# A change to a kernel

A Trainium2 kernel in raw Bass. Each change is traced through the code before it is run; then its result is given, and at the end why.

## The inputs

From the reference program:

~~~python
kernel_name = 'mk_gnn_resnorm_d2_gnn_r8_43d098'
~~~

The reference program's inputs, by name, type and shape:

~~~text
x: float32 [6250, 128]
src: int32 [100000]
dst: int32 [100000]
edge_attr_64: float32 [100000, 64]
edge_weight: float32 [100000]
L0_gnn_Wm: float32 [257, 128]
L0_gnn_bm: float32 [128]
L0_gnn_W1: float32 [256, 128]
L0_gnn_b1: float32 [128]
L0_gnn_W2: float32 [128, 128]
L0_gnn_b2: float32 [128]
L1_gnn_node_att_W: float32 [3, 128, 128]
L1_gnn_rel_att_W: float32 [3, 128, 128]
L1_gnn_rel_att_W1: float32 [3, 64, 128]
L1_gnn_rel_att_b1: float32 [3, 128]
L1_gnn_rel_att_W2: float32 [3, 128]
L1_gnn_rel_att_b2: float32 [3]
L1_gnn_node_fc_W: float32 [128, 128]
L1_gnn_node_fc_b: float32 [128]
L1_gnn_edge_fc_W: float32 [64, 64]
L1_gnn_edge_fc_b: float32 [64]
L1_gnn_out_fc_W: float32 [256, 128]
L1_gnn_out_fc_b: float32 [128]
L1_gnn_gate_W: float32 [128, 1]
L1_gnn_gate_b: float32 [1]
~~~

## The kernel

This version passes the check below. Parts that the changes do not touch are left out, as marked.

~~~python
from contextlib import ExitStack
import concourse.bass as bass
from concourse import mybir
F32 = mybir.dt.float32
I32 = mybir.dt.int32
BF16 = mybir.dt.bfloat16
F32R = mybir.dt.float32r
ALU = mybir.AluOpType
ACT = mybir.ActivationFunctionType
X = mybir.AxisListType.X
P = 128
N, E, D, DE, M = 6250, 100000, 128, 64, 3
NT = -(-E // P)
TC = -(-NT // P)
W = 32
JC = 8
JP = JC * P
GJ = 4
NG = 4
# ... lines 20 to 24 left out
NP = NBLK * P
ACCW = NP + W
# ... lines 27 to 32 left out
MAXIT = -(-(NT + -(-N // W)) // IJ)
# ... lines 34 to 41 left out
    def wait(self, n=None):
# ... lines 43 to 53 left out
def sems(nc, ctx, *names):
    return [ctx.enter_context(nc.semaphore(n)) for n in names]
def tensors(nc, ctx):
    def sb(name, shape, dt=F32):
        return ctx.enter_context(nc.sbuf_tensor(name, shape, dt))
    t = {}
    t["ident"] = sb("ident", [P, P])
    t["ones"] = sb("ones", [P, P])
    t["iota_w"] = sb("iota_w", [P, GJ, W])
# ... lines 63 to 68 left out
    t["hT"] = sb("hT", [P, ACCW])
    t["has_n"] = sb("has_n", [P, NBLK])
    t["gate_n"] = sb("gate_n", [P, NBLK])
    t["acc"] = sb("acc", [P, 4, ACCW])
    t["gate_col"] = sb("gate_col", [P, M, JP])
    t["att_col"] = sb("att_col", [P, JP])
    t["psum"] = [ctx.enter_context(nc.psum_tensor(f"bank{i}", [P, 512], F32)) for i in range(8)]
    return t
def region(nc, ctx, name, words):
    return Carve(ctx.enter_context(nc.sbuf_tensor(name, [P, words], F32))[:, :])
class Carve:
    def __init__(self, region):
        self.region, self.at = region, 0
    def __call__(self, cols, dt=F32, parts=P):
        words = cols if dt in (F32, I32) else -(-cols // 2)
        ap = self.region[0:parts, self.at:self.at + words]
        self.at += words
        assert self.at <= self.region.shape[1], self.at
        return ap if dt == F32 else ap.bitcast(dt)
def phase_tables(nc, t, i, d):
    with ExitStack() as ctx:
        (ld, ldw, cst, ch, stt, peS, peR, jr, peT, cpT, flat, back, pb, bcp, brow) = sems(
# ... lines 91 to 93 left out
        ldx = sems(nc, ctx, "a_x_even_loaded", "a_x_odd_loaded")
        bst = sems(nc, ctx, "a_b_even_stored", "a_b_odd_stored")
        ca = region(nc, ctx, "a_region", 12600)
# ... lines 97 to 101 left out
        accf = t["acc"][:, :, :].rearrange("p a b -> p (a b)")
# ... lines 103 to 115 left out
        zero = ca(M * P)
# ... lines 117 to 130 left out
        bank = t["psum"]
        ident, ones = t["ident"], t["ones"]
# ... lines 133 to 135 left out
        def _(pool):
            c = Count(pool, cst)
            c.add(nc.gpsimd.memset(ident[:, :], 0.0))
            c.add(nc.gpsimd.memset(ones[:, :], 1.0))
            c.wait()
            c.add(nc.gpsimd.affine_select(out=ident[:, :], in_=ident[:, :], compare_op=ALU.not_equal, fill=1.0,
# ... lines 142 to 146 left out
            c.add(nc.gpsimd.iota(t["iota_w"][:, :, :], [[0, GJ], [1, W]], base=0, channel_multiplier=0,
# ... lines 148 to 152 left out
            pool.wait_ge(ch, CH_TJ)
# ... lines 154 to 157 left out
        def _(sp):
# ... lines 159 to 169 left out
            sp.wait_ge(ch, CH_REC)
            sp.dma_start(d["tiles"].rearrange("(c p) w -> p c w", p=P), rec).then_inc(stt, 16)
            sp.dma_start(d["gates"][NT // IJ * IJ:TC * P, :], zero[0:TC * P - NT // IJ * IJ, :]).then_inc(flat, 16)
# ... lines 173 to 182 left out
            sp.wait_ge(ch, CH_FLAGS)
# ... lines 184 to 191 left out
            sp.wait_ge(ch, CH_BASE)
            sp.dma_start(d["base"].rearrange("(c p) -> c p", p=P), baseI).then_inc(back, 16)
            sp.wait_ge(back, 16)
# ... lines 195 to 200 left out
        def _(dve):
            c = Count(dve, ch)
# ... lines 203 to 226 left out
            c.add(nc.vector.memset(zero, 0.0))
# ... lines 228 to 242 left out
            c.link(nc.vector.scalar_tensor_tensor(base, tmp8, float(W), job[:, :, FIRST], ALU.mult, ALU.add))
            c.link(nc.vector.tensor_scalar(base, base, float(N), None, ALU.min))
            c.link(nc.vector.tensor_tensor(rel, job[:, :, DST:DST + P],
                                           base.unsqueeze(2).to_broadcast([P, JC, P]), ALU.subtract))
            c.link(nc.vector.tensor_scalar(valid, rel, 0.0, None, ALU.is_ge))
            c.link(nc.vector.scalar_tensor_tensor(valid, rel, float(W), valid, ALU.is_lt, ALU.mult))
# ... lines 249 to 258 left out
            assert c.n == CH_BASE
            for n, dst in enumerate((t["src_col"], t["rel_col"], t["end_col"])):
                for half in range(2):
                    dve.wait_ge(peT, 2 + 2 * n + half)
                    nc.vector.tensor_copy(dst[:, half * 512:half * 512 + 512],
                                          bank[2 + half][:, :]).then_inc(cpT, 1)
        @block.tensor
        def _(pe):
            pe.wait_ge(cst, 9)
            def product(c):
                pe.wait_ge(ldx[c % 2], 16 * (c // 2 + 1))
                if c:
                    pe.wait_ge(bcp, c)
                for b in range(CB):
                    o = bank[4 + b // 4][:, b % 4 * P:b % 4 * P + P]
                    last = nc.tensor.matmul(o, xr[c % 2][:, b * P:(b + 1) * P], ws, start=True, stop=True)
                last.then_inc(pb, 1)
            pe.wait_ge(ldw, 32)
            product(0)
            pe.wait_ge(ch, CH_KM)
            nc.tensor.matmul(bank[0][:, 0:TC], upper, km, start=True, stop=False)
            nc.tensor.matmul(bank[0][:, 0:TC], ones[:, :], kcum, start=False, stop=True)
            nc.tensor.matmul(bank[1][:, 0:1], ones[:, :], kall, start=True, stop=True).then_inc(peS, 1)
            pe.wait_ge(ch, CH_KM + 2)
            for k in range(TC):
                last = nc.tensor.matmul(bank[2 + k // 4][:, k % 4 * P:k % 4 * P + P],
                                        rec[:, k, START:START + 1].to_broadcast([P, P]), ident[:, :],
                                        start=True, stop=True)
            last.then_inc(peR, 1)
            for c in range(1, NCH):
                product(c)
            pe.wait_ge(ch, CH_FLAGS)
            nc.tensor.matmul(bank[0][0:JC, 0:P], base, ident[:, :], start=True, stop=True).then_inc(peT, 1)
            for n, field in enumerate((job[:, :, SRC:SRC + P], rel, relend)):
                for half in range(2):
                    if n:
                        pe.wait_ge(cpT, 2 * n - 1 + half)
                    for k in range(4):
                        last = nc.tensor.matmul(bank[2 + half][:, k * P:(k + 1) * P], field[:, half * 4 + k, :],
                                                ident[:, :], start=True, stop=True)
                    last.then_inc(peT, 1)
        @block.scalar
        def _(act):
            for c in range(NCH):
                act.wait_ge(pb, c + 1)
                if c >= 2:
                    act.wait_ge(bst[c % 2], 16 * (c // 2))
                nc.scalar.activation(bo[c % 2][:, 0:4 * P], bank[4][:, :], ACT.Copy)
                nc.scalar.activation(bo[c % 2][:, 4 * P:CN], bank[5][:, 0:CN - 4 * P], ACT.Copy).then_inc(bcp, 1)
CH_KM = 13
CH_REC = CH_KM + 3 + 1 + 5
CH_TJ = CH_REC + 2 + 2 + JC + 1
CH_FLAGS = CH_TJ + 12 + 5
CH_BASE = CH_FLAGS + 1
def group_bases(nc, t, eng_type, it, q):
    _, v = nc.values_load_multi_w_load_instructions(
        t["base_row"][0:1, bass.ds(it * IJ + q * GJ, GJ)], engines=[eng_type], min_val=0, max_val=N,
        skip_runtime_bounds_check_because="the table's entries are held to at most N when it is made")
    return v
def iterations(eng, t):
    return eng.value_load(t["nit"][0:1, 0:1], min_val=NT // IJ, max_val=MAXIT)
def gather_rows(nc, pool, t, table, idx, rows, idx_ready, slot_free, gathered, stored=None, ahead=False):
    nit = iterations(pool, t)
    def group(it, q):
        pool.wait_ge(idx_ready, it * NG + (q + 1))
        for sem, per in slot_free:
            pool.wait_ge(sem, it * (NG * per) + (q + 1) * per)
        if stored:
            pool.wait_ge(stored[q], it * 16 + 16)
        hold(pool)
        for j in range(GJ):
            s = q * GJ + j
            pool.indirect_dma_start(rows[:, s, :], None, table,
                                    bass.IndirectOffsetOnAxis(idx[:, s:s + 1], 0)).then_inc(gathered[q], 16)
    with pool.Fori(0, nit) as it:
        for q in range(NG):
            group(it, q)
    if ahead:
# ... lines 337 to 353 stand in the diff
        idx = ca(IJ, I32)
        rst = [ca(G4, BF16) for _ in range(NG)]
# ... lines 356 to 361 stand in the diff
        rt = [[ca(G4) for _ in range(M)] for _ in range(2)]
        gout = [cb(G4) for _ in range(2)]
        bf, b1, w2 = ca(M), ca(M), ca(M)
        w2m = ca(M * W)
        ww9 = cb(P, BF16)
        ones16 = cb(P, BF16)
        weT, w1, be = cb(2 * DE, parts=DE), cb(M * P, parts=DE), cb(1, parts=DE)
        start = cb(16)
        bank = t["psum"]
        p1b, p2b, p3b, tb, gb = bank[0:2], bank[2], bank[3], bank[4:7], bank[7]
        ident, ones = t["ident"], t["ones"]
        P3 = [p3b[:, h * 256:h * 256 + 256].rearrange("p (a j w) -> p a j w", a=2, j=GJ) for h in range(2)]
        block = ctx.enter_context(nc.Block())
        CREDIT = NG
# ... lines 376 to 382 stand in the diff
        def _(sp):
            sp.dma_start(weT[:, 0:DE], i["weT"]).then_inc(wld, 16)
            sp.dma_start(weT[:, DE:2 * DE], i["weT"]).then_inc(wld, 16)
            sp.dma_start(w1.rearrange("d (m f) -> d m f", m=M), i["w1"].rearrange("m d f -> d m f")).then_inc(wld, 16)
            sp.dma_start(be, i["be"]).then_inc(wld, 16)
            sp.dma_start(b1, i["b1T"]).then_inc(wld, 16)
            sp.dma_start(w2, i["w2T"]).then_inc(wld, 16)
            sp.wait_ge(zero, 2)
            sp.dma_start(ww9[0:9, :], d["ww9"]).then_inc(wld, 16)
            nit = iterations(sp, t)
            def load(it, q):
                s = q % NG
                at = (it * NG + q) * G4
                sp.wait_ge(scd, it * NG + (q + 1))
                hold(sp)
                sp.dma_start(rst[s], d["reset"][bass.ds(at, G4)].partition_broadcast(P)).then_inc(ld[s], 16)
                sp.wait_ge(p1, it * NG + (q + 1))
                hold(sp)
                sp.dma_start(w9[s][0:9, :], d["w9"][:, bass.ds(at, G4)]).then_inc(ld[s], 16)
                sp.wait_ge(es, it * NG + (q + 1))
                hold(sp)
                for half in range(2):
                    sp.dma_start(ea[s][half * DE:(half + 1) * DE, :],
                                 i["eaT"][bass.ds(it * NG + q, 1), :, :].rearrange("a d e -> (a d) e")
                                 ).then_inc(ld[s], 16)
            load(0, 0)
            load(0, 1)
            with sp.Fori(0, nit) as it:
                for q in range(NG):
                    load(it, q + 2)
                    sp.wait_ge(gc, it * NG + (q + 1 + CREDIT))
                    hold(sp)
                    store_gates(sp, d, gout[q % 2], it * NG + q, gst[q % 2])
            sp.wait_ge(wld, 7 * 16)
            sp.wait_ge(ld[1], nit * 64 + 64)
            hold(sp)
            for n in range(2):
                sp.wait_ge(gst[n], nit * 32 + 16)
            hold(sp)
        @block.tensor
        def _(pe):
            pe.wait_ge(wld, 7 * 16)
            nc.tensor.matmul(bank[0][:, 0:M * P], weT, w1, start=True, stop=True)
            for m in range(M):
                last = nc.tensor.matmul(bank[1][:, m:m + 1], w1[:, m * P:(m + 1) * P], be, start=True, stop=True)
            last.then_inc(pre, 1)
            pe.wait_ge(pre2, 1)
            nit = iterations(pe, t)
            def rows_in(it, q):
                s = q % NG
# ... lines 433 to 438 stand in the diff
                    last = nc.tensor.matmul(b[:, j * P:(j + 1) * P], rows[:, s * GJ + j, :], ident[:, :],
                                            start=False, stop=(j == GJ - 1))
                last.then_inc(p1, 1)
            def mlp(it, q):
                pe.wait_ge(es, it * NG + (q + 1 + CREDIT))
                for m in range(M):
                    if m < 2:
                        pe.wait_ge(ra, it * (2 * NG) + (2 * (q - 1 + CREDIT) + m + 1))
                    else:
                        pe.wait_ge(rd, it * NG + (q + CREDIT))
                    nc.tensor.matmul(tb[m][:, :], wfr[:, m * P:(m + 1) * P], ear[q % 2][:, :], start=True, stop=False)
                    nc.tensor.matmul(tb[m][:, :], wfr[:, (M + m) * P:(M + m + 1) * P], ear[q % 2][:, :],
                                     start=False, stop=True).then_inc(tm, 1)
            def rows_back(it, q):
                pe.wait_ge(scd, it * NG + (q + 1 + CREDIT))
                pe.wait_ge(st, it * NG + (q + CREDIT))
                for j in range(GJ):
                    last = nc.tensor.transpose(p2b[:, j * P:(j + 1) * P], scan[q % 2][:, j * P:(j + 1) * P],
                                               ident[:, :])
                last.then_inc(t2, 1)
            def dots(it, q):
                pe.wait_ge(ra, it * (2 * NG) + 2 * (q + 1 + CREDIT))
                pe.wait_ge(rd, it * NG + (q + 1 + CREDIT))
                pe.wait_ge(gc, it * NG + (q + CREDIT))
                for m in range(M):
                    last = nc.tensor.matmul(gb[m * W:(m + 1) * W, :], w2m[:, m * W:(m + 1) * W], rt[q % 2][m],
                                            start=True, stop=True)
                last.then_inc(dt, 1)
# ... lines 467 to 476 stand in the diff
            mlp(0, 0)
            rows_back(0, 0)
            with pe.Fori(0, nit) as it:
                for q in range(NG):
                    rows_in(it, q + 1)
                    mlp(it, q + 1)
# ... lines 483 to 488 stand in the diff
            act.wait_ge(zero, 2)
            def relus(it, q):
                for m in range(2):
                    act.wait_ge(tm, it * (3 * NG) + (3 * (q + CREDIT) + m + 1))
                    if m == 0:
                        act.wait_ge(dt, it * NG + (q - 2 + 1 + CREDIT))
# ... lines 495 to 501 stand in the diff
            with act.Fori(0, nit) as it:
# ... lines 503 to 514 stand in the diff
            c.add(nc.vector.memset(scan[(NG - 1) % 2], -BIG))
            nc.vector.memset(t["acc"][:, 0:2, :], 0.0).then_inc(zero, 1)
            c.add(nc.vector.memset(ww9, 0.0))
            c.add(nc.vector.memset(ones16, 1.0))
            c.add(nc.vector.memset(w2m, 0.0))
            for q in range(NG - 1):
                c.add(nc.vector.memset(w9[q], 0.0))
            c.wait()
            nc.vector.memset(w9[NG - 1], 0.0).then_inc(zero, 1)
            nc.vector.tensor_copy(idx, t["src_col"][:, 0:IJ]).then_inc(idxr, NG)
            dve.wait_ge(pre, 1)
            c.link(nc.vector.tensor_copy(wfr[:, 0:M * P], bank[0][:, 0:M * P]))
            c.add(nc.vector.tensor_copy(w2m.rearrange("p (m w) -> p m w", m=M)[:, :, 0], w2))
            c.link(nc.vector.tensor_tensor(wfr[:, M * P:2 * M * P], bank[0][:, 0:M * P],
                                           wfr[:, 0:M * P].bitcast(F32), ALU.subtract))
            nc.vector.tensor_tensor(bf, bank[1][:, 0:M], b1, ALU.add).then_inc(pre2, 1)
            c.wait()
            nit = iterations(dve, t)
            iota = t["iota_w"][:, :, :]
            def ahead(it, q):
                s = q % NG
                g = it * NG
                again = q // NG
                col = it * IJ + q * GJ
                dve.wait_ge(ld[s], it * 64 + 64 * (again + 1))
                dve.wait_ge(tm, it * (3 * NG) + 3 * (q - 2 + 1 + CREDIT))
                nc.vector.tensor_copy(ear[q % 2][:, :], ea[s]).then_inc(hp, 1)
                dve.wait_ge(hp, g + (q + 1))
                nc.vector.tensor_tensor(ear[q % 2][DE:P, :], ea[s][DE:P, :], ear[q % 2][DE:P, :].bitcast(F32),
                                        ALU.subtract).then_inc(es, 1)
                dve.wait_ge(p1, g + (q + 1 + CREDIT))
                dve.wait_ge(t2, g + (q - 2 + 1 + CREDIT))
                dve.wait_ge(scd, g + (q + CREDIT))
                nc.vector.tensor_tensor_scan(scan[q % 2], rst[s], p1b[q % 2][:, :],
                                             scan[(q + 1) % 2][:, G4 - 1:G4], ALU.add, ALU.max).then_inc(scd, 1)
                dve.wait_ge(ex, g + (q + 1))
                rel = t["end_col"][:, bass.ds(col, GJ)].unsqueeze(2).to_broadcast([P, GJ, W])
                nc.vector.tensor_tensor(ends[s].rearrange("p (j w) -> p j w", j=GJ), iota, rel,
                                        ALU.is_equal).then_inc(ehd, 1)
                nc.vector.tensor_tensor(ends16[s].rearrange("p (j w) -> p j w", j=GJ), iota, rel,
                                        ALU.is_equal).then_inc(ehd, 1)
                dve.wait_ge(gat[s], it * 64 + 64 * (again + 1))
                hold(dve)
                nc.vector.tensor_copy(idx[:, s * GJ:(s + 1) * GJ],
                                      t["src_col"][:, bass.ds(col + IJ, GJ)]).then_inc(idxr, 1)
                dve.wait_ge(tm, it * (3 * NG) + 3 * (q + 1 + CREDIT))
                dve.wait_ge(dt, g + (q - 2 + 1 + CREDIT))
                nc.vector.tensor_scalar(rt[q % 2][2], tb[2][:, :], bf[:, 2:3], 0.0, ALU.add,
                                        ALU.max).then_inc(rd, 1)
            ahead(0, 0)
            with dve.Fori(0, nit) as it:
                for q in range(NG):
                    ahead(it, q + 1)
                    dve.wait_ge(dt, it * NG + (q + 1 + CREDIT))
                    dve.wait_ge(gst[q % 2], it * 32 + (16 * (q // 2) + 16))
                    nc.vector.tensor_copy(gout[q % 2][0:M * W, :], gb[0:M * W, :]).then_inc(gc, 1)
def hold(eng):
    eng.nop(nofuse=True)
def store_gates(sp, d, src, g, sem):
    sp.dma_start(d["gates"][bass.ds(g * GJ, GJ), :].rearrange("t (m e) -> m t e", m=M),
                 src[0:M * W:W, :].rearrange("m (t e) -> m t e", t=GJ)).then_inc(sem, 16)
def phase_softmax(nc, t, i, d, gates):
    heads = M if gates else 1
    with ExitStack() as ctx:
        (ld, gat, sg, tr, fs, cl, req, giv, xr, xd, done, ws, wl, tr2, tr2c, ch) = sems(
            nc, ctx, *[("c_" if gates else "e_") + n for n in (
                "loaded", "gathered", "sigmoid", "transposed", "flat_stored",
                "chunks_loaded", "carry_asked", "carry_given", "exp_asked", "exp_done", "head_done",
                "weights_stored",
                "weights_loaded", "back_transposed", "back_copied", "chain")])
        ca = region(nc, ctx, "c_region" if gates else "e_region", 11400)
        valid, keep, stop = ca(FLAT), ca(FLAT), ca(FLAT)
        never, reset, go = ca(FLAT), ca(FLAT), ca(FLAT)
        v, f, b, e = ca(FLAT), ca(FLAT), ca(FLAT), ca(FLAT)
        mins = ca(3)
        minrow = [ca(P, parts=1) for _ in range(3)]
        row = ca(P, parts=1)
        crow = ca(P + 1, parts=1)
        ccol = ca(1)
# ... lines 594 to 596 left out
        if gates:
            cb = Carve(t["acc"][:, 2:4, :].rearrange("p a b -> p (a b)"))
# ... lines 599 to 604 left out
        bank = t["psum"]
        ident, ones = t["ident"], t["ones"]
# ... lines 607 to 652 left out
        def _(pe):
            if not gates:
                for k in range(JC):
                    last = nc.tensor.transpose(bank[2 + k // 4][:, k % 4 * P:k % 4 * P + P],
                                               t["att_col"][:, k * P:(k + 1) * P], ident[:, :])
                last.then_inc(tr, 1)
            n = 0
            for k in (1, 2) if gates else (0, 1, 2):
                n += 1
                pe.wait_ge(req, n)
                nc.tensor.matmul(bank[0][0:1, 0:P], mins[:, k:k + 1], ident[:, :], start=True, stop=True
                                 ).then_inc(giv, 1)
            for m in range(heads):
                for last_state, off in (fwd, bwd) if gates else (fwd, bwd, fwd, bwd):
                    n += 1
                    pe.wait_ge(req, n)
                    nc.tensor.matmul(bank[0][0:1, 0:P], last_state, ident[:, :], start=True, stop=True
# ... lines 670 to 675 left out
            for m in range(heads):
                for half in range(2):
                    if m:
                        pe.wait_ge(tr2c, 2 * m - 1 + half)
                    for k in range(4):
                        last = nc.tensor.transpose(bank[2 + half][:, k * P:(k + 1) * P],
                                                   out[m][:, (half * 4 + k) * P:(half * 4 + k + 1) * P], ident[:, :])
                    last.then_inc(tr2, 1)
        @block.vector
        def _(dve):
            c = Count(dve, ch)
# ... lines 687 to 704 left out
            def carried(last, through, op0, op1, init, back):
# ... lines 706 to 708 left out
                if back:
# ... lines 710 to 739 left out
            for m in range(heads):
                for half in range(2):
                    dve.wait_ge(tr2, 2 * m + half + 1)
                    dst = t["gate_col"][:, m, :] if gates else t["att_col"][:, :]
                    nc.vector.tensor_copy(dst[:, half * 512:half * 512 + 512], bank[2 + half][:, :]).then_inc(tr2c, 1)
def layer_norm(c, act_ask, act_done, n, parts, mean, cen, sq, std, out, before_out=()):
# ... lines 746 to 750 left out
    for (a, z), view in parts:
        c.add(v.tensor_tensor(cen[:, a:z, :], view, mean[:, a:z].unsqueeze(2).to_broadcast([P, z - a, D]),
# ... lines 753 to 760 left out
    return v.tensor_tensor(out, cen, std.unsqueeze(2).to_broadcast([P, CB, D]), ALU.mult)
# ... lines 762 to 764 left out
def phase_nodes0(nc, t, i, d):
    with ExitStack() as ctx:
        (wld, xl, xrl, xb, xu, sA, sF, hsc, sH, sR, sO, ask, root, ln, sT, sTc, sh, shc, x1s, hst, eps_s, ch, chn) = sems(
# ... lines 768 to 772 left out
        ca = region(nc, ctx, "n_region", 12600)
        cb = Carve(t["acc"][:, 2:4, :].rearrange("p a b -> p (a b)"))
# ... lines 775 to 784 left out
        bank = t["psum"]
        ident, ones = t["ident"], t["ones"]
        acc = t["acc"]
# ... lines 788 to 791 left out
        def _(sp):
            for dst, src in ((wd, i["Wm"][0:D, :]), (w1a, i["W1"][0:D, :]), (w1b, i["W1"][D:2 * D, :]), (w2, i["W2"]),
                             (fc, i["fc"]), (bm, i["bm"]), (b1, i["b1"]), (fcb, i["fcb"]), (gw, i["gw"]),
                             (b2r, i["b2v"].partition_broadcast(P)), (fcbr, i["fcbrow"])):
                sp.dma_start(dst, src).then_inc(wld, 16)
# ... lines 797 to 813 left out
        def _(pool):
            for n, (s, per) in enumerate([(hst, 16), (x1s, 16), (shc, 4)]):
                nc.gpsimd.memset(start[:, n:n + 1], 0.0).then_inc(s, per)
            pool.wait_ge(wld, 11 * 16)
            with pool.Fori(0, NCH) as c:
                pool.wait_ge(xrl, c * 16 + 16)
                nc.gpsimd.tensor_tensor(xrow, xrow, b2r.unsqueeze(1).to_broadcast([P, CB, P]), ALU.add).then_inc(xb, 1)
        @block.tensor
        def _(pe):
            pe.wait_ge(wld, 11 * 16)
# ... lines 824 to 837 left out
            def out(c):
# ... lines 839 to 845 left out
                for k in range(CB):
                    last = nc.tensor.matmul(bank[5][:, SIDE + k:SIDE + k + 1], hasc[:, k * P:(k + 1) * P],
                                            ident[:, 0:1], start=True, stop=True)
                last.then_inc(sO, 1)
            def turn(c):
                pe.wait_ge(ln, c + 1)
                pe.wait_ge(shc, c * 4 + 4)
                for h, (a, z) in enumerate(HALVES):
                    for k in range(a, z):
                        last = nc.tensor.transpose(bank[6 + h][:, (k - a) * P:(k - a + 1) * P], x1[:, k, :], ident[:, :])
                last.then_inc(sT, 1)
# ... lines 857 to 873 left out
            with pe.Fori(0, NCH - 2) as c:
                hidden(c + 1)
                out(c + 1)
                turn(c)
# ... lines 878 to 881 left out
            turn(NCH - 2)
            h_of(NCH - 2)
            turn(NCH - 1)
            h_of(NCH - 1)
        @block.scalar
        def _(act):
            act.wait_ge(wld, 11 * 16)
# ... lines 889 to 896 left out
            def copy_x1(c):
                act.wait_ge(sT, c + 1)
                for h, (a, z) in enumerate(HALVES):
                    last = nc.scalar.activation(x1T[:, a * P:z * P], bank[6 + h][:, 0:(z - a) * P], ACT.Copy)
                last.then_inc(sTc, 1)
            def copy_h(c):
# ... lines 903 to 905 left out
                nc.scalar.activation(t["gate_n"][:, bass.ds(c * CB, CB)], bank[7][:, SIDE:SIDE + CB], ACT.Copy)
                for h, (a, z) in enumerate(HALVES):
                    nc.scalar.activation(hrow[:, a:z, :], blocks_view(bank[6 + h], a, z), ACT.Copy).then_inc(shc, 1)
# ... lines 909 to 911 left out
            def copy_has(c):
                act.wait_ge(sO, c)
                hold(act)
                nc.scalar.activation(hasc, acc[:, 1, bass.ds(c * CN, CN)], ACT.Copy).then_inc(hsc, 1)
# ... lines 916 to 927 left out
        def _(dve):
            nc.vector.memset(eps, EPS).then_inc(eps_s, 1)
            nc.vector.memset(t["hT"][:, NP:ACCW], 0.0).then_inc(eps_s, 1)
            nc.vector.memset(mean, 0.0).then_inc(ask, 1)
            dve.wait_ge(wld, 11 * 16)
            PER, PERN = 2, 1 + 5
            def aggregate(it):
                c = Count(dve, ch, it * PER)
                dve.wait_ge(sA, it + 1)
                for h in range(2):
                    at = it * CN + h * H
                    c.add(nc.vector.scalar_tensor_tensor(agg[:, h * H:(h + 1) * H], bank[h][:, 0:H], bm,
                                                         acc[:, 1, bass.ds(at, H)], ALU.add, ALU.mult))
                c.wait()
                nc.vector.tensor_tensor(agg, agg, acc[:, 0, bass.ds(it * CN, CN)], ALU.add).then_inc(sF, 1)
# ... lines 943 to 951 left out
                last.then_inc(xu, 1)
                dve.wait_ge(xu, it + 1)
                layer_norm(c, ask, root, it + 1, [((0, CB), v)], mean, cen, sq, std, x1,
                           before_out=[(x1s, it * 16 + 16), (sT, it)]).then_inc(ln, 1)
                assert c.n == PERN
            aggregate(0)
            norm(0)
            aggregate(1)
            with dve.Fori(0, NCH - 2) as c:
                norm(c + 1)
                aggregate(c + 2)
            norm(NCH - 1)
def one_hot(nc, t, table, col, out):
    rel = table[:, bass.ds(col, GJ)].unsqueeze(2).to_broadcast([P, GJ, W])
    return nc.vector.tensor_tensor(out, t["iota_w"][:, :, :], rel, ALU.is_equal)
def phase_scores(nc, t, i, d):
    with ExitStack() as ctx:
        (zero, idxr, tp, hc, wbr, wbs, gw, amd, acd, ohs, ats) = sems(nc, ctx, *["d_" + n for n in (
            "zeroed", "idx_ready", "transposed", "columns_copied", "weights_built", "sums_done",
            "products_done", "products_masked", "windows_added", "one_hot", "scores_stored")])
        gat = sems(nc, ctx, *[f"d_gathered{q}" for q in range(NG)])
        sst = sems(nc, ctx, *[f"d_rows_stored{q}" for q in range(NG)])
        ca = region(nc, ctx, "d_region", 9000)
        G4 = GJ * P
        rows = ca(IJ * P).rearrange("p (s f) -> p s f", f=P)
        idx = ca(IJ, I32)
        hs = [ca(G4) for _ in range(2)]
        oh = [ca(GJ * W).rearrange("p (j w) -> p j w", j=GJ) for _ in range(2)]
        wb = [ca(GJ * M * W).rearrange("p (j m w) -> p j m w", j=GJ, m=M) for _ in range(2)]
        am = [ca(GJ * W).rearrange("p (j w) -> p j w", j=GJ) for _ in range(2)]
        start = ca(16)
        bank = t["psum"]
        tb, sb, pb = bank[0:2], bank[2:4], bank[4:6]
        acc = t["acc"]
        block = ctx.enter_context(nc.Block())
        CREDIT = NG
        @block.gpsimd
        def _(pool):
            for n, (s, per) in enumerate([(tp, 1), (hc, 1), (wbr, 1), (wbs, 1), (gw, 1), (amd, 1), (acd, GJ), (ats, 1)] + [(s, 4) for s in sst]):
                nc.gpsimd.memset(start[:, n:n + 1], 0.0).then_inc(s, per * CREDIT)
            gather_rows(nc, pool, t, d["h"], idx, rows, idxr, [(tp, 1), (wbs, 1)], gat, sst)
        @block.sync
        def _(sp):
            nit = iterations(sp, t)
            with sp.Fori(0, nit) as it:
                for q in range(NG):
                    sp.wait_ge(gat[q], it * 64 + 64)
                    hold(sp)
                    sp.dma_start(d["hsp"][bass.ds(it * NG + q, 1), :, :].rearrange("a p n -> (a p) n"),
                                 rows[:, q * GJ:(q + 1) * GJ, :].rearrange("p s f -> p (s f)")).then_inc(sst[q], 16)
            for q in range(NG):
                sp.wait_ge(sst[q], nit * 16 + 16)
            hold(sp)
        @block.tensor
        def _(pe):
            nit = iterations(pe, t)
            with pe.Fori(0, nit) as it:
                for q in range(NG):
                    g = it * NG
                    base = group_bases(nc, t, mybir.EngineType.PE, it, q)
                    pe.wait_ge(gat[q], it * 64 + 64)
                    pe.wait_ge(hc, g + (q - 2 + 1 + CREDIT))
                    for j in range(GJ):
                        last = nc.tensor.transpose(tb[q % 2][:, j * P:(j + 1) * P], rows[:, q * GJ + j, :],
                                                   t["ident"][:, :])
                    last.then_inc(tp, 1)
                    pe.wait_ge(wbr, g + (q + 1 + CREDIT))
                    pe.wait_ge(acd, it * (NG * GJ) + (q - 2 + 1 + CREDIT) * GJ)
                    for j in range(GJ):
                        last = nc.tensor.matmul(sb[q % 2][:, j * M * W:(j + 1) * M * W], rows[:, q * GJ + j, :],
                                                wb[q % 2][:, j, :, :].rearrange("p m w -> p (m w)"),
                                                start=True, stop=True)
                    last.then_inc(wbs, 1)
                    pe.wait_ge(hc, g + (q + 1 + CREDIT))
                    pe.wait_ge(amd, g + (q - 2 + 1 + CREDIT))
                    for j in range(GJ):
                        last = nc.tensor.matmul(pb[q % 2][:, j * W:(j + 1) * W], hs[q % 2][:, j * P:(j + 1) * P],
                                                t["hT"][:, bass.ds(base[j], W)], start=True, stop=True)
# ... lines 1030 to 1035 stand in the diff
                    act.wait_ge(tp, it * NG + (q + 1 + CREDIT))
                    act.wait_ge(gw, it * NG + (q - 2 + 1 + CREDIT))
                    nc.scalar.activation(hs[q % 2], tb[q % 2][:, :], ACT.Copy).then_inc(hc, 1)
        @block.vector
# ... lines 1040 to 1047 stand in the diff
                dve.wait_ge(amd, g + (q - 2 + 1 + CREDIT))
                one_hot(nc, t, t["rel_col"], col, oh[q % 2]).then_inc(ohs, 1)
                dve.wait_ge(ohs, g + (q + 1))
                dve.wait_ge(wbs, g + (q - 2 + 1 + CREDIT))
                nc.vector.tensor_tensor(
                    wb[q % 2], oh[q % 2].unsqueeze(2).to_broadcast([P, GJ, M, W]),
                    t["gate_col"][:, :, bass.ds(col, GJ)].rearrange("p m j -> p j m").unsqueeze(3)
                    .to_broadcast([P, GJ, M, W]), ALU.mult).then_inc(wbr, 1)
            weights(0, 0)
            nit = iterations(dve, t)
            with dve.Fori(0, nit) as it:
                for q in range(NG):
                    g = it * NG
                    col = it * IJ + q * GJ
                    base = group_bases(nc, t, mybir.EngineType.DVE, it, q)
                    weights(it, q + 1)
                    dve.wait_ge(gat[q], it * 64 + 64)
                    hold(dve)
                    nc.vector.tensor_copy(idx[:, q * GJ:(q + 1) * GJ],
                                          t["src_col"][:, bass.ds(col + IJ, GJ)]).then_inc(idxr, 1)
                    dve.wait_ge(wbs, g + (q + 1 + CREDIT))
                    for j in range(GJ):
                        dve.wait_ge(acd, it * (NG * GJ) + ((q + CREDIT) * GJ + j))
                        w = acc[:, 1:1 + M, bass.ds(base[j], W)]
                        nc.vector.tensor_tensor(w, w, sb[q % 2][:, j * M * W:(j + 1) * M * W].rearrange(
                            "p (m w) -> p m w", m=M), ALU.add).then_inc(acd, 1)
                    dve.wait_ge(gw, g + (q + 1 + CREDIT))
                    dve.wait_ge(ats, g + (q - 2 + 1 + CREDIT))
                    nc.vector.tensor_tensor(am[q % 2], pb[q % 2][:, 0:GJ * W].rearrange("p (j w) -> p j w", j=GJ),
                                            oh[q % 2], ALU.mult).then_inc(amd, 1)
                    dve.wait_ge(amd, g + (q + 1 + CREDIT))
                    nc.vector.reduce_sum(t["att_col"][:, bass.ds(col, GJ)], am[q % 2], X).then_inc(ats, 1)
def phase_sums(nc, t, i, d):
    with ExitStack() as ctx:
        (ohs, war, ws, wc, wt, acd, zero) = sems(
            nc, ctx, "f_one_hot", "f_weights_built", "f_sums_done", "f_sums_copied", "f_sums_transposed",
            "f_windows_added", "f_zeroed")
        ld = sems(nc, ctx, *[f"f_rows_loaded{q}" for q in range(NG)])
        ca = region(nc, ctx, "f_region", 6000)
        G4 = GJ * P
        rows = [ca(G4) for _ in range(NG)]
        oh = [ca(GJ * W).rearrange("p (j w) -> p j w", j=GJ) for _ in range(NG)]
        wa = [ca(GJ * W).rearrange("p (j w) -> p j w", j=GJ) for _ in range(NG)]
        sums = [ca(P) for _ in range(2)]
        start = ca(16)
        bank = t["psum"]
        into = [t["acc"][:, 0, :], t["hT"][:, :]]
        block = ctx.enter_context(nc.Block())
        CREDIT = NG
        @block.sync
        def _(sp):
            nit = iterations(sp, t)
            with sp.Fori(0, nit) as it:
                for q in range(NG):
                    sp.wait_ge(ws, it * NG + (q + 1))
                    hold(sp)
                    sp.dma_start(rows[q], d["hsp"][bass.ds(it * NG + q, 1), :, :].rearrange("a p n -> (a p) n")
                                 ).then_inc(ld[q], 16)
            sp.wait_ge(ws, nit * NG + 1)
            hold(sp)
            sp.dma_start(rows[0], d["hsp"][0, :, :]).then_inc(ld[0], 16)
        @block.tensor
        def _(pe):
            nit = iterations(pe, t)
            def sum_rows(it, q):
                pe.wait_ge(ld[q % NG], it * 16 + 16 * (q // NG + 1))
                pe.wait_ge(war, it * NG + (q + 1 + CREDIT))
                pe.wait_ge(wc, it * NG + (q - 2 + 1 + CREDIT))
                for j in range(GJ):
                    last = nc.tensor.matmul(bank[q % 2][j * W:(j + 1) * W, 0:P], wa[q % NG][:, j, :],
                                            rows[q % NG][:, j * P:(j + 1) * P], start=True, stop=True)
                last.then_inc(ws, 1)
            sum_rows(0, 0)
            with pe.Fori(0, nit) as it:
                for q in range(NG):
                    g = it * NG
                    sum_rows(it, q + 1)
                    pe.wait_ge(wc, g + (q + 1 + CREDIT))
                    pe.wait_ge(acd, it * (NG * GJ) + (q - 2 + 1 + CREDIT) * GJ)
                    nc.tensor.transpose(bank[2 + q % 2][:, 0:P], sums[q % 2], t["ident"][:, :]).then_inc(wt, 1)
        @block.scalar
        def _(act):
            nit = iterations(act, t)
            with act.Fori(0, nit) as it:
                for q in range(NG):
                    act.wait_ge(ws, it * NG + (q + 1 + CREDIT))
                    act.wait_ge(wt, it * NG + (q - 2 + 1 + CREDIT))
                    nc.scalar.activation(sums[q % 2], bank[q % 2][:, 0:P], ACT.Copy).then_inc(wc, 1)
        @block.gpsimd
        def _(pool):
            for n, (s, per) in enumerate([(ohs, 1), (war, 1), (ws, 1), (wc, 1), (wt, 1), (acd, GJ)]):
                nc.gpsimd.memset(start[:, n:n + 1], 0.0).then_inc(s, per * CREDIT)
            nit = iterations(pool, t)
            def weights(it, q):
                pool.wait_ge(ohs, it * NG + (q + 1 + CREDIT))
                pool.wait_ge(ws, it * NG + (q - NG + 1 + CREDIT))
                nc.gpsimd.tensor_tensor(
                    wa[q % NG], oh[q % NG],
                    t["att_col"][:, bass.ds(it * IJ + q * GJ, GJ)].unsqueeze(2).to_broadcast([P, GJ, W]),
# ... lines 1147 to 1152 left out
        def _(dve):
            nc.vector.memset(t["hT"][:, :], 0.0).then_inc(zero, 1)
            dve.wait_ge(zero, 1)
# ... lines 1156 to 1158 left out
            with dve.Fori(0, nit) as it:
                for q in range(NG):
# ... lines 1161 to 1164 left out
                    for j in range(GJ):
                        dve.wait_ge(acd, it * (NG * GJ) + ((q + CREDIT) * GJ + j - 1))
                        w = into[j % 2][:, bass.ds(base[j], W)]
                        nc.vector.tensor_tensor(w, w, bank[2 + q % 2][:, j * W:(j + 1) * W], ALU.add).then_inc(acd, 1)
def phase_nodes1(nc, t, i, d, out):
    with ExitStack() as ctx:
        (wld, wp, wc, gs, cf, hl, xl, su, sr, sT, su_v, mx, mxc, ask, root, ln, ost, eps_s, ch) = sems(
# ... lines 1172 to 1175 left out
        ca = region(nc, ctx, "g_region", 12600)
# ... lines 1177 to 1187 left out
        bank = t["psum"]
        ident = t["ident"]
        acc = t["acc"]
# ... lines 1191 to 1193 left out
        def _(sp):
            for dst, src in ((att.rearrange("p (m f) -> p m f", m=M), i["attT"].rearrange("m j d -> j m d")),
# ... lines 1196 to 1198 left out
                sp.dma_start(dst, src).then_inc(wld, 16)
# ... lines 1200 to 1209 left out
        def _(pe):
            pe.wait_ge(wld, 6 * 16)
# ... lines 1212 to 1218 left out
            with pe.Fori(0, NCH) as c:
                pe.wait_ge(sr, c + 1)
                for s in range(2):
                    nc.tensor.matmul(bank[1 + s][:, 0:H], w[0], t["hT"][:, bass.ds(c * CN + s * H, H)],
                                     start=True, stop=False)
                    for k in range(1 + M):
                        last = nc.tensor.matmul(bank[1 + s][:, 0:H], w[k], acc[:, k, bass.ds(c * CN + s * H, H)],
# ... lines 1226 to 1229 left out
                for s, (a, z) in enumerate(HALVES):
                    for k in range(a, z):
                        last = nc.tensor.transpose(bank[3 + s][:, (k - a) * P:(k - a + 1) * P], u[:, k * P:(k + 1) * P],
                                                   ident[:, :])
                last.then_inc(sT, 1)
        @block.scalar
        def _(act):
            act.wait_ge(wld, 6 * 16)
            nc.scalar.activation(gate, t["gate_n"][:, :], ACT.Sigmoid, bias=gb).then_inc(gs, 1)
            act.wait_ge(wp, 1)
            for k in range(1 + M):
                nc.scalar.activation(w[k], bank[0][:, k * P:(k + 1) * P], ACT.Copy, scale=1.0 / 3.0).then_inc(wc, 1)
# ... lines 1242 to 1250 left out
        def _(pool):
# ... lines 1252 to 1254 left out
            with pool.Fori(0, NCH) as c:
# ... lines 1256 to 1259 left out
                cc.add(nc.gpsimd.tensor_tensor(rest, h, chh[:, bass.ds(c * CB, CB)].unsqueeze(2)
                                               .to_broadcast([P, CB, P]), ALU.mult))
                cc.add(nc.gpsimd.tensor_tensor(x1, x1, cx[:, bass.ds(c * CB, CB)].unsqueeze(2)
                                               .to_broadcast([P, CB, P]), ALU.mult))
# ... lines 1264 to 1266 left out
        def _(dve):
            nc.vector.memset(eps, EPS).then_inc(eps_s, 1)
            dve.wait_ge(gs, 1)
            c0 = Count(dve, ch)
# ... lines 1271 to 1276 left out
            with dve.Fori(0, NCH) as it:
                c = Count(dve, ch, it * PER + PRE)
                dve.wait_ge(sT, it + 2)
                dve.wait_ge(mx, it + 2)
                for s, (a, z) in enumerate(HALVES):
                    c.add(nc.vector.tensor_tensor(v[:, a:z, :], blocks_view(bank[3 + s], a, z),
                                                  cu[:, bass.ds(it * CB + a, z - a)].unsqueeze(2)
                                                  .to_broadcast([P, z - a, P]), ALU.mult))
# ... lines 1285 to 1341 left out
~~~

## The check

Each version is built for the chip and then run in the instruction-level simulator with its race detector on. The run must end, and the outputs must be finite and agree with the reference within bounds. A version can fail by a data race, a semaphore race, a deadlock, NaN or inf, wrong values, a read of memory that it has not written, or a refusal by the build. The simulator fills memory that was never written with NaN and refuses most reads of bytes that still belong to an earlier tile. The race detector takes semaphore waits and drains, with what follows from them, as order. Queue order serves between TensorE's matmuls and transposes, except in the row-tile case below; on another engine it does not order a compute instruction's write after an earlier compute instruction's read, whatever the distance. It also counts as data races, when nothing orders them, two engines on one PSUM bank and 32-partition quadrant, reads included; two matmuls from different row tiles of one tiling mode into one bank and quadrant; and two Pool instructions in which different Q7 cores both read or both write the same 16 partitions, the cores being counted from each operand's start partition. A wait on an engine's compute instruction covers its earlier compute instructions. Most reads of SBUF or PSUM bytes last written under another tensor's name are refused, padding included.

## Change 1, to the kernel above

~~~diff
--- before.py
+++ after.py
@@ -337,17 +337,17 @@
         group(nit, 0)
 def phase_layer0(nc, t, i, d):
     with ExitStack() as ctx:
-        (wld, pre, pre2, zero, idxr, p1, scd, t2, ehd, st, ex, acd, es, tm, ra, rd, dt, gc, hp, ch) = sems(
+        (wld, pre, pre2, zero, idxr, p1, scd, t2, ehd, st, pk, pkc, ex, acd, es, tm, ra, rd, dt, gc, hp, ch) = sems(
             nc, ctx, "b_weights_loaded", "b_fold_product", "b_fold_copied", "b_zeroed", "b_idx_ready",
             "b_transposed_in", "b_scanned", "b_transposed_back", "b_ends_built", "b_back_copied",
-            "b_ends_picked", "b_windows_written", "b_features_split", "b_mlp_product", "b_relu_act",
+            "b_ends_picked", "b_picked_copied", "b_picked_turned", "b_windows_written", "b_features_split", "b_mlp_product", "b_relu_act",
             "b_relu_dve", "b_dots_done", "b_gates_copied", "b_high_parts", "b_chain")
         gat = sems(nc, ctx, *[f"b_gathered{q}" for q in range(NG)])
         ld = sems(nc, ctx, *[f"b_edge_data_loaded{q}" for q in range(NG)])
         gst = sems(nc, ctx, *[f"b_gates_stored{q}" for q in range(2)])
         wfr = ctx.enter_context(nc.sbuf_tensor("b_wf", [P, 2 * M * P], F32R))
         ear = [ctx.enter_context(nc.sbuf_tensor(f"b_ea{q}", [P, GJ * P], F32R)) for q in range(2)]
-        ca = region(nc, ctx, "b_region", 10800)
+        ca = region(nc, ctx, "b_region", 11056)
         cb = Carve(t["acc"][:, 2:4, :].rearrange("p a b -> p (a b)"))
         G4 = GJ * P
         rows = ca(IJ * P).rearrange("p (s f) -> p s f", f=P)
@@ -356,6 +356,7 @@
         w9 = [cb(G4, BF16) for _ in range(NG)]
         scan = [ca(G4) for _ in range(2)]
         back = [ca(G4) for _ in range(2)]
+        picked = [ca(P) for _ in range(2)]
         ends = [ca(GJ * W) for _ in range(NG)]
         ends16 = [ca(GJ * W, BF16) for _ in range(NG)]
         ea = [cb(G4) for _ in range(NG)]
@@ -376,7 +377,8 @@
         @block.gpsimd
         def _(pool):
             for n, (s, per) in enumerate([(scd, 1), (p1, 1), (t2, 1), (ex, 1), (st, 1), (acd, GJ), (rd, 1), (dt, 1),
-                                          (ra, 2), (tm, M), (gc, 1), (es, 1), (gst[0], 4), (gst[1], 4)]):
+                                          (ra, 2), (tm, M), (gc, 1), (es, 1), (gst[0], 4), (gst[1], 4),
+                                          (pk, 1), (pkc, 1)]):
                 nc.gpsimd.memset(start[:, n:n + 1], 0.0).then_inc(s, per * CREDIT)
             gather_rows(nc, pool, t, d["B"], idx, rows, idxr, [(p1, 1)], gat, ahead=True)
         @block.sync
@@ -433,6 +435,7 @@
                 pe.wait_ge(gat[s], it * 64 + 64 * (q // NG + 1))
                 pe.wait_ge(ld[s], it * 64 + 64 * (q // NG + 1))
                 pe.wait_ge(scd, it * NG + (q - 2 + 1 + CREDIT))
+                pe.wait_ge(pkc, it * NG + (q - 2 + 1 + CREDIT))
                 b = p1b[q % 2]
                 nc.tensor.matmul(b[:, :], ww9, w9[s], start=True, stop=False)
                 for j in range(GJ):
@@ -467,10 +470,15 @@
             def pick(it, q):
                 pe.wait_ge(st, it * NG + (q + 1 + CREDIT))
                 pe.wait_ge(ehd, it * (2 * NG) + 2 * (q + 1))
-                pe.wait_ge(acd, it * (NG * GJ) + (q - 2 + 1 + CREDIT) * GJ)
                 for j in range(GJ):
-                    nc.tensor.matmul(P3[q % 2][:, 0, j, :], back[q % 2][:, j * P:(j + 1) * P],
-                                     ends[q][:, j * W:(j + 1) * W], start=True, stop=True)
+                    last = nc.tensor.matmul(p1b[q % 2][j * W:(j + 1) * W, 0:P],
+                                            ends[q][:, j * W:(j + 1) * W], back[q % 2][:, j * P:(j + 1) * P],
+                                            start=True, stop=True)
+                last.then_inc(pk, 1)
+            def turn(it, q):
+                pe.wait_ge(pkc, it * NG + (q + 1 + CREDIT))
+                pe.wait_ge(acd, it * (NG * GJ) + (q - 1 + 1 + CREDIT) * GJ)
+                nc.tensor.transpose(P3[q % 2][:, 0, :, :].rearrange("p j w -> p (j w)"), picked[q % 2], ident[:, :])
                 nc.tensor.matmul(P3[q % 2][:, 1, :, :].rearrange("p j w -> p (j w)"), ones16, ends16[q],
                                  start=True, stop=True).then_inc(ex, 1)
             rows_in(0, 0)
@@ -483,6 +491,7 @@
                     dots(it, q)
                     pick(it, q)
                     rows_back(it, q + 1)
+                    turn(it, q)
         @block.scalar
         def _(act):
             nit = iterations(act, t)
@@ -495,7 +504,7 @@
                     nc.scalar.activation(rt[q % 2][m], tb[m][:, :], ACT.Relu, bias=bf[:, m:m + 1]).then_inc(ra, 1)
             def copy_back(it, q):
                 act.wait_ge(t2, it * NG + (q + 1 + CREDIT))
-                act.wait_ge(ex, it * NG + (q - 2 + 1 + CREDIT))
+                act.wait_ge(pk, it * NG + (q - 2 + 1 + CREDIT))
                 nc.scalar.activation(back[q % 2], p2b[:, :], ACT.Copy).then_inc(st, 1)
             relus(0, 0)
             copy_back(0, 0)
@@ -503,12 +512,15 @@
                 for q in range(NG):
                     base = group_bases(nc, t, mybir.EngineType.Activation, it, q)
                     relus(it, q + 1)
+                    act.wait_ge(pk, it * NG + (q + 1 + CREDIT))
+                    act.wait_ge(ex, it * NG + (q - 2 + 1 + CREDIT))
+                    nc.scalar.activation(picked[q % 2], p1b[q % 2][:, 0:P], ACT.Copy).then_inc(pkc, 1)
+                    copy_back(it, q + 1)
                     act.wait_ge(ex, it * NG + (q + 1 + CREDIT))
                     for j in range(GJ):
                         act.wait_ge(acd, it * (NG * GJ) + ((q + CREDIT) * GJ + j))
                         nc.scalar.activation(t["acc"][:, 0:2, bass.ds(base[j], W)], P3[q % 2][:, :, j, :],
                                              ACT.Copy).then_inc(acd, 1)
-                    copy_back(it, q + 1)
         @block.vector
         def _(dve):
             c = Count(dve, ch)
@@ -1030,6 +1042,10 @@
                     last.then_inc(gw, 1)
         @block.scalar
         def _(act):
+            act.wait_ge(zero, 1)
+            for k in range(2, 1 + M):
+                nc.scalar.activation(acc[:, k, :], t["att_col"][:, 0:1].to_broadcast([P, ACCW]), ACT.Copy
+                                     ).then_inc(zero, 1)
             nit = iterations(act, t)
             with act.Fori(0, nit) as it:
                 for q in range(NG):
@@ -1040,8 +1056,9 @@
         def _(dve):
             nc.vector.tensor_copy(idx, t["src_col"][:, 0:IJ]).then_inc(idxr, NG)
             nc.vector.memset(t["att_col"][:, :], 0.0).then_inc(zero, 1)
-            nc.vector.memset(acc[:, :, :], 0.0).then_inc(zero, 1)
-            dve.wait_ge(zero, 2)
+            for k in range(2):
+                nc.vector.memset(acc[:, k, :], 0.0).then_inc(zero, 1)
+            dve.wait_ge(zero, 5)
             def weights(it, q):
                 g = it * NG
                 col = it * IJ + q * GJ
~~~

### Trace

1. The hunks in order.
- Names: adds semaphores pk and pkc; b_region goes from 10800 to 11056 words.
- `picked`: two [128,128] fp32 buffers.
- Pool credits: (pk,1) and (pkc,1), in `start` columns 14 and 15.
- `rows_in`: adds a wait on pkc.
- `pick`: matmuls now write p1b[q%2] (banks 0/1) at partitions 32j. The acd wait leaves it.
- `turn` (new): transposes picked into P3 (bank 3), runs the ones16 matmul and increments ex.
- PE loop: turn(q) follows rows_back(q+1).
- ACT: copy_back waits on pk instead of ex; a picked copy is added; copy_back moves ahead of the windows.
- phase_scores: ACT fills acc[:,2] and acc[:,3] from att_col; DVE zeroes planes 0 and 1 and waits for 5.

2. Names and space. The tuple has 22 names. The list has 5+5+4+3+5 = 22 strings in the same order: `b_picked_copied` names pk and `b_picked_turned` names pkc. The labels mislead, but each name is unique. Semaphores in the phase are 22+4+4+2 = 32.
The `ca` carves are rows 2048, idx 16, rst 1024, scan 1024, back 1024, picked 256, ends 512, ends16 256, rt 3072, bf/b1/w2 9 and w2m 96, in all 9337 of 11056 words. The assertion holds. `start = cb(16)` has columns 0..15, and there are now 16 credits, so it is exactly full.

3. Total SBUF. Phase b takes 11056*4 + 3072 + 4096 = 51392 B, against 50400 B for a_region, so b may be the peak. If NBLK is 49, acc and hT take 126080 B, gate_col and att_col 16384, ident/ones/iota 1536 and has_n/gate_n 392, together 144392 B. Three 4096 B tables and a 4096 B base_row would make 160776, and with phase b 212168 B, against about 208 KiB. The table shapes and NBLK are in left-out lines, so the total cannot be formed exactly. Growth is 1024 B, and the printed part does not show an overflow. The risk stays open.

4. Are the new operands of pick legal and right? lhsT is ends [128,32], rhs is back [128,128], and the output is 32 partitions at 32j by 128 columns. Output partitions 32j:32j+32 are column tile j. Each start=True clears one bank × quadrant, as the Trainium skill's PSUM page states, so the four products do not disturb each other. Row j*32+w holds sum over p of ends[p,j,w]*back[p,j*128+f]. The old product put the same sum at [f,j,w]. The transpose of picked gives [f,(j w)], exactly P3[:,0,:,:], which is 128 contiguous columns. All 128 partitions by 128 columns are written before the copy reads them.

5. Bank 0/1 hazards. Can pick(q) write p1b[q%2] while scan q reads it? pick waits `st >= q+1+4`, so copy_back(q) is done; that waited on t2, and rows_back(q) waited on scd q+1+4. Scan q has finished.
rows_in(0,1) fills bank 1 while pick(0) uses bank 0. Then rows_in(0,2), issued at q=1, waits pkc >= 5, which is picked copy 0. A middle trip, it=3, q=2: rows_in(3,3) waits pkc >= 12+2+4 = 18, meaning 14 copies, numbers 0..13; group 15 reuses bank 1, last used by group 13. At the loop's edge, rows_in(it,4) waits it*4+7, which is group it*4+2 copied. DVE's scan of group q+2 waits on p1 from that rows_in, so it cannot meet ACT's read in that bank.

6. Bank 3 is shared by both halves of P3. Can turn(q) write one half while ACT reads the other? turn waits acd >= it*16+(q+4)*4. For q=0, it=0 that is 16, the pool credit 4*4. For q=1 it is 20, all four windows of group 0. All windows of q-1 are over before the transpose. ACT's next reads wait on ex for q, incremented by the second matmul after the transpose. The tightened `q - 1` is what shuts this conflict.

7. SBUF reuse.
- back: copy_back(q+1) waits pk >= q+4, so pick(q-1), the last reader of that slot, is done. ex is no longer needed, since turn does not read back.
- picked: copy q waits ex >= q-2+1+4, so turn(q-2) has read the slot. turn(q) waits pkc >= q+5.
- ends/ends16: DVE waits ex >= g+q+1; less the credit 4 this is turn(q-4), issued after pick(q-4), so both readers are finished. turn reads ends16 after pick's ehd wait of 2*(q+1), which covers both builds.
- p2b: rows_back(q+1) still waits for st from copy_back(q).

8. Could PE's own pk increments stand in for the pool credits? pick(0) needs st >= 5, hence copy_back(0), which needs pk >= 3 from the pool. The first PE increment follows the credit. rows_in(0,0) needs pkc >= 3 from the pool before any ACT increment. Ordered in both cases.

9. Deadlock, one trip at q. PE: rows_in(q+1), mlp(q+1), dots(q), pick(q), rows_back(q+1), turn(q). ACT: relus(q+1) after mlp(q+1); picked q after pick(q) and turn(q-2); copy_back(q+1) after rows_back(q+1) and pick(q-1); then windows q after turn(q). DVE's scan q+1 needs rows_in(q+1) and rows_back(q-1), and its end tables need only turn(q-3). turn(q) needs picked q and windows q-1, both earlier on ACT than anything that needs turn(q). Had copy_back stayed behind the windows, rows_back(q+1) would still not wait on it, needing st only for q. First trip: turn(0) needs pkc 5 and acd 16; both arrive. Last trip: the look-ahead rows_in(nit-1,4) needs the copy of group 4*nit-2, done in the trip before. No cycle.

10. Accumulation window writes: ACT still chains them with `acd >= ... (q+CREDIT)*GJ + j`, and acc planes 0:2 are written in the same order. base registers are loaded before relus, as they were.

11. phase_scores. Does ACT read att_col before it is zeroed? DVE's att_col memset is the first increment of zero, and ACT waits 1; the other DVE increments come later on the same engine. The step-0 broadcast reads one fp32 column and writes 6304 or so fp32 words per partition, under the 64K SBUF free limit on the ScalarE page. Planes 2 and 3 become 0. DVE waits 5 = 1+2+2, which requires all five increments, before it overwrites acc[:,1:4] or att_col. DVE touches only planes 0 and 1 meanwhile. Nothing else in the phase writes zero.

12. Weighing. Every moved wait has a replacement: the old pick's acd wait became turn's stronger one, and ex before copy_back became pk. The riskiest new access is PE's write into banks 0/1 after DVE's scan and around ACT's copy, closed by the added `pkc` wait in rows_in and the st chain. The residual doubt is the unseen SBUF total. The forecast is a pass.

Verdict before the run: it passes the check (chance of passing: 88 in 100).

### Result

The version passed the check.

## Why change 1 passed

A near version failed with a data race:

~~~text
PsumBankConflict: PSUM bank conflict (core 0): PE WRITE(bank3) and the earlier Activation READ(bank3) both use PSUM bank 3, partitions 0-31, and nothing orders them: the earlier instruction is Activation instruction #25 and engine PE is only synchronized with Activation instructions through #21.
Prior Instruction I-1098 : ACT Activation out=[dt.float32@acc_set:R[Activation_tmp_1096][[25216, 128], [6304, 2], [1, 32]]] in=[dt.float32@bank3_set+96:[[512, 128], [128, 2], [1, 32]], 0, 1, 0] func=ActivationFunctionType.Copy  update:S[b_windows_written]++1
[cut]
~~~

From that version to this one:

~~~diff
--- before.py
+++ after.py
@@ -436,4 +436,5 @@
                 pe.wait_ge(ld[s], it * 64 + 64 * (q // NG + 1))
                 pe.wait_ge(scd, it * NG + (q - 2 + 1 + CREDIT))
+                pe.wait_ge(pkc, it * NG + (q - 2 + 1 + CREDIT))
                 b = p1b[q % 2]
                 nc.tensor.matmul(b[:, :], ww9, w9[s], start=True, stop=False)
@@ -470,7 +471,6 @@
                 pe.wait_ge(st, it * NG + (q + 1 + CREDIT))
                 pe.wait_ge(ehd, it * (2 * NG) + 2 * (q + 1))
-                pe.wait_ge(acd, it * (NG * GJ) + (q - 2 + 1 + CREDIT) * GJ)
                 for j in range(GJ):
-                    last = nc.tensor.matmul(P3[q % 2][j * W:(j + 1) * W, 0, :, :].rearrange("p j w -> p (j w)"),
+                    last = nc.tensor.matmul(p1b[q % 2][j * W:(j + 1) * W, 0:P],
                                             ends[q][:, j * W:(j + 1) * W], back[q % 2][:, j * P:(j + 1) * P],
                                             start=True, stop=True)
@@ -478,4 +478,5 @@
             def turn(it, q):
                 pe.wait_ge(pkc, it * NG + (q + 1 + CREDIT))
+                pe.wait_ge(acd, it * (NG * GJ) + (q - 1 + 1 + CREDIT) * GJ)
                 nc.tensor.transpose(P3[q % 2][:, 0, :, :].rearrange("p j w -> p (j w)"), picked[q % 2], ident[:, :])
                 nc.tensor.matmul(P3[q % 2][:, 1, :, :].rearrange("p j w -> p (j w)"), ones16, ends16[q],
@@ -514,6 +515,5 @@
                     act.wait_ge(pk, it * NG + (q + 1 + CREDIT))
                     act.wait_ge(ex, it * NG + (q - 2 + 1 + CREDIT))
-                    nc.scalar.activation(picked[q % 2], P3[q % 2][:, 0, :, :].rearrange("p j w -> p (j w)"),
-                                         ACT.Copy).then_inc(pkc, 1)
+                    nc.scalar.activation(picked[q % 2], p1b[q % 2][:, 0:P], ACT.Copy).then_inc(pkc, 1)
                     copy_back(it, q + 1)
                     act.wait_ge(ex, it * NG + (q + 1 + CREDIT))
~~~

The place most easily broken is bank 3, which holds both halves of `P3`. In the first kernel `pick` wrote it with an `acd` wait reaching only group q-2. Activation ran its windows before `copy_back(it, q + 1)`, so the `st` wait in the `pick` of q also covered the windows of q-1. The change moves `copy_back` ahead of the windows, and `st` no longer covers them.

The near version still let `pick` write bank 3. Its message has an Activation read at `bank3_set+96`, the fourth window of an even group, as #25, with PE synchronized only through #21. Four windows after `copy_back` fit that gap. The PE write is likely the next `pick`, whose first matmul covers partitions 0-31; the message does not print it.

Here `pick` writes `p1b[q % 2]`. Bank 3 is written only in `turn`, after `pe.wait_ge(pkc, ...)`. The picked copy of q follows the windows of q-1 on Activation, and by the stated check rule a wait on an engine's compute instruction covers its earlier compute instructions. The added `acd` wait, q-1, says the same directly. In banks 0 and 1 the `st` chain puts `pick` after the scan, and the `pkc` wait in `turn` of q-1 already puts `rows_in` of q+1 after the picked copy of q-1; the `pkc` wait in `rows_in` says the same directly. The deciding rule, one bank and quadrant shared by two engines without order, comes from the message and agrees with the Trainium skill's PSUM page.

On a chip. No chip run of this version is shown, and a pass in the simulator leaves that open.

The trace in hindsight. The forecast was right. Steps 5 and 6 decided it: they order banks 0/1 and bank 3.

Step 2 is false in "`b_picked_copied` names pk and `b_picked_turned` names pkc": by position `b_ends_picked` names pk, `b_picked_copied` names pkc and `b_picked_turned` names ex.

Step 6 is false in "is what shuts this conflict": the `pkc` wait in `turn` already covers the windows of q-1.

Step 12 is false in naming the added `pkc` wait in `rows_in` as what closes the access: the `pkc` wait in the `turn` of q-1, earlier on PE than `rows_in` of q+1, already covers that copy.

Step 9 counts each q as a trip, so "done in the trip before" holds: group 4*nit-2 is q=2 of the same last `Fori` trip.

Step 3 rested on left-out table shapes and a guessed NBLK; the pass settles that the space suffices, and the message's 6304 fits NBLK 49.

To carry over. When a copy is moved ahead of other reads on its engine, list what each wait on that copy's semaphore used to cover, and check every PSUM bank those reads touch for a writer that relied on it.
